# A change to a kernel

A Trainium2 kernel in Tile. Each change is traced through the code before it is run; then its result is given, and at the end why.

## The inputs

From the reference program:

~~~python
kernel_name = 'mk_conv_preact_d4_conv_nchw32_f53d75'
~~~

The reference program's inputs, by name, type and shape:

~~~text
x: float32 [8, 32, 256, 256]
L0_conv_w1: float32 [32, 32, 3, 3]
L0_conv_b1: float32 [32]
L0_conv_g1: float32 [32]
L0_conv_beta1: float32 [32]
L0_conv_w2: float32 [32, 32, 3, 3]
L0_conv_b2: float32 [32]
L0_conv_g2: float32 [32]
L0_conv_beta2: float32 [32]
L1_conv_t_grid: float32 [1, 256]
L1_conv_x_grid: float32 [1, 256]
L1_conv_wp1r: float32 [32, 32, 4]
L1_conv_wp1i: float32 [32, 32, 4]
L1_conv_wp2r: float32 [32, 32, 4]
L1_conv_wp2i: float32 [32, 32, 4]
L1_conv_wrr: float32 [32, 32, 4, 4]
L1_conv_wri: float32 [32, 32, 4, 4]
L2_conv_pn_g: float32 [32]
L2_conv_pn_b: float32 [32]
L2_conv_k1_ln_g: float32 [16]
L2_conv_k1_ln_b: float32 [16]
L2_conv_k1_ws: float32 [16, 128]
L2_conv_k1_wb: float32 [16, 16]
L2_conv_k1_bb: float32 [16]
L2_conv_k2_ln_g: float32 [16]
L2_conv_k2_ln_b: float32 [16]
L2_conv_k2_ws: float32 [16, 128]
L2_conv_k2_wb: float32 [16, 16]
L2_conv_k2_bb: float32 [16]
L2_conv_k3_ln_g: float32 [32]
L2_conv_k3_ln_b: float32 [32]
L2_conv_k3_ws: float32 [32, 256]
L2_conv_k3_wb: float32 [32, 32]
L2_conv_k3_bb: float32 [32]
L2_conv_k4_ln_g: float32 [32]
L2_conv_k4_ln_b: float32 [32]
L2_conv_k4_ws: float32 [32, 256]
L2_conv_k4_wb: float32 [32, 32]
L2_conv_k4_bb: float32 [32]
~~~

## The kernel

This version passes the check below. Parts that the changes do not touch are left out, as marked.

~~~python
import heapq
import math
from contextlib import ExitStack
import numpy as np
import concourse.bass as bass
import concourse.tile as tile
from concourse import mybir
from concourse._compat import with_exitstack
F32 = mybir.dt.float32
AF = mybir.ActivationFunctionType
ALU = mybir.AluOpType
AX = mybir.AxisListType
PSUM = bass.MemoryType.PSUM
DRAM = bass.MemoryType.DRAM
P = 128
NB = 8
NC = 32
# ... lines 18 to 20 left out
FD = 512
UN = 4 * FD
# ... lines 23 to 27 left out
NGRID = 8
# ... lines 29 to 35 left out
LOG_SET = "natural_log_exp_and_others"
# ... lines 37 to 42 left out
        self.stat = stat
        self.kept = {}
    def keep(self, name, pool=None):
        if name not in self.kept:
            src = self.ins[name]
            t = (pool or self.const).tile(list(src.shape), F32, name=f"k_{name}", tag=f"k_{name}", bufs=1)
            self.nc.sync.dma_start(t[:], src)
            if pool is not None:
                return t
            self.kept[name] = t
        return self.kept[name]
    def fill(self, name, value):
        if name not in self.kept:
            t = self.const.tile([P, 1], F32, name=f"f_{name}", tag=f"f_{name}")
            self.nc.gpsimd.memset(t[:], value)
            self.kept[name] = t
        return self.kept[name]
class Buf:
    def __init__(self, pool, shape, tag, bufs, late=0.0):
        self.pool, self.shape, self.tag, self.bufs, self.late = pool, shape, tag, bufs, late
        self.log = []
        self.users = 0
        self.held = False
        self.tile = None
    def __getitem__(self, key):
        return self.get()[key]
    def get(self):
        if self.tile is None:
            self.tile = self.pool.tile(self.shape, F32, name=self.tag, tag=self.tag, bufs=self.bufs)
        return self.tile
class Task:
    def __init__(self, rank, engine, took, fn, bufs, lag):
        self.rank, self.engine, self.took, self.fn, self.bufs, self.lag = rank, engine, took, fn, bufs, lag
        self.after = []
# ... lines 77 to 82 left out
        self.job = 0
    def add(self, engine, took, fn, reads=(), writes=(), sums=(), lag=None, lead=0.0):
        both = [(x, "r") for x in reads] + [(x, "w") for x in writes] + [(x, "s") for x in sums]
        both = [((x, None) if isinstance(x, Buf) else x, kind) for x, kind in both]
        bufs = list({id(x[0]): x[0] for x, _ in both}.values())
        task = Task((self.job - lead, len(self.tasks)), engine, took, fn, bufs, self.LAG if lag is None else lag)
        before = {}
        for (buf, part), kind in both:
            for other, p, k in buf.log:
                if (part is None or p is None or p == part) and (kind != k or kind == "w"):
                    before[id(other)] = other
            buf.log.append((task, part, kind))
        for other in before.values():
            if other is not task:
                other.after.append(task)
                task.left += 1
        for buf in bufs:
            if not buf.users and buf.tag is not None:
                turn = (self.job + buf.late, len(self.tasks))
                self.turns.setdefault(buf.tag, []).append((turn, id(buf)))
            buf.users += 1
        self.tasks.append(task)
# ... lines 105 to 110 left out
        count = 0
# ... lines 112 to 168 left out
        self.buf = buf
    def tile(self, shape, dtype, name, tag):
        return self.buf.get()
# ... lines 172 to 175 left out
    half = cx.stat.tile([P, n], F32, name="half", tag=f"half_{tag}", bufs=1)
# ... lines 177 to 179 left out
def combine_stats(cx, psum, mv, avg, eps, scale, bias, minus_mean=None):
# ... lines 181 to 194 left out
def flat(ap):
    return ap.rearrange("p a b -> p (a b)")
class Strip:
    def __init__(self, cx, plan, work, psum, wconv, bias, out, bn):
        self.cx, self.plan, self.work, self.psum = cx, plan, work, psum
        self.wconv, self.bias, self.out, self.bn = wconv, bias, out, bn
        self.gather, self.spread, self.halo = (cx.keep(n) for n in ("gather", "spread", "halo"))
# ... lines 202 to 206 left out
    def narrow(self, tag, bufs=1):
        return Buf(self.work, [P, FD], tag, bufs)
    @staticmethod
    def inner(pad, k, rows=UR, at=0):
        lo = 1 + UR * k + at
        return pad[:, lo : lo + rows, 1 : W + 1]
    def clear(self, pad):
        nc = self.cx.nc
        def go():
            nc.gpsimd.memset(pad[:, :, 0:1], 0.0)
            nc.gpsimd.memset(pad[:, :, W + 1 : W + 2], 0.0)
            nc.gpsimd.memset(pad[0:32, 0:1, :], 0.0)
            nc.gpsimd.memset(pad[96:128, RB + 1 : RB + 2, :], 0.0)
        self.plan.add("POOL", 2.0, go, [], [(pad, "border")])
    def norms(self, pn, sq, k):
        nc = self.cx.nc
        def go():
            for j in range(4):
                nc.tensor.matmul(
                    pn[32 * j : 32 * j + 32, :],
                    self.gather[:, k, :],
                    sq[:, j * FD : (j + 1) * FD],
                    start=k == 0,
                    stop=k == NU - 1,
                )
# ... lines 232 to 244 left out
        nc, plan = self.cx.nc, self.plan
# ... lines 246 to 270 left out
    def convolution(self, pad, b, k, w):
        nc, plan = self.cx.nc, self.plan
        acc = [Buf(self.psum, [P, 2, FD], "acc", 2) for _ in range(2)]
# ... lines 274 to 291 left out
            plan.add("PE", 3.6, lambda t=t: taps(range(3 * t, 3 * t + 3)), near + [w] * isinstance(w, Buf), acc)
# ... lines 293 to 312 left out
        for h in range(2):
# ... lines 314 to 319 left out
            plan.add(
                "DVE", 1.28,
                lambda pf=pf, h=h: nc.vector.tensor_tensor(
# ... lines 323 to 339 left out
    def cut(self, s, pn, lead=0.0):
        nc, plan = self.cx.nc, self.plan
# ... lines 342 to 349 left out
        nc, plan = self.cx.nc, self.plan
        w, p, z, f = (self.narrow(x) for x in ("w", "p", "z", "f"))
        act = lambda o, i, *a, **k: plan.add("ACT", 0.65, lambda: nc.scalar.activation(o[:], i[:], *a, **k), [i], [o])
        ts = lambda o, i, *a: plan.add("DVE", 0.4, lambda: nc.vector.tensor_scalar(o[:], i[:], *a), [i], [o])
        tt = lambda o, x, y, op: plan.add("DVE", 0.6, lambda: nc.vector.tensor_tensor(o[:], x[:], y[:], op), [x, y], [o])
        stt = lambda o, x, c, y, *ops: plan.add(
            "DVE", 0.6, lambda: nc.vector.scalar_tensor_tensor(o[:], x[:], c, y[:], *ops), [x, y], [o]
# ... lines 357 to 359 left out
        act(f, w, AF.Exp, scale=-0.5)
        act(w, w, AF.Exp, scale=0.5)
        ts(w, w, CLIP, None, ALU.min)
        act(p, w, AF.Ln, bias=1.0)
        act(z, w, AF.Ln, bias=1.0, scale=-1.0)
# ... lines 365 to 380 left out
    plan = strip.plan
# ... lines 382 to 384 left out
        for job in evenly(convs, prep):
# ... lines 386 to 390 left out
def first_pass(cx, x, v1):
# ... lines 392 to 395 left out
    with (
        cx.tc.tile_pool(name="padA", bufs=2) as padp,
        cx.tc.tile_pool(name="workA", bufs=2) as work,
        cx.tc.tile_pool(name="psA", bufs=2, space=PSUM) as psum,
    ):
        plan = Plan()
# ... lines 402 to 457 left out
def batch_norm(cx, bn, gamma, beta, tag):
    nc = cx.nc
    mv = cx.stat.tile([P, 2], F32, name="bmv", tag=f"bmv{tag}")
    nc.vector.bn_aggr(mv[:], bn[:])
    sb = cx.stat.tile([P, 2], F32, name="bsb", tag=f"bsb{tag}")
    with cx.tc.tile_pool(name=f"psBN{tag}", bufs=1, space=PSUM) as psum:
# ... lines 464 to 467 left out
def second_pass(cx, v1, sb, v2):
# ... lines 469 to 472 left out
    with (
        cx.tc.tile_pool(name="padB", bufs=2) as padp,
        cx.tc.tile_pool(name="workB", bufs=2) as work,
        cx.tc.tile_pool(name="psB", bufs=2, space=PSUM) as psum,
    ):
        plan = Plan()
# ... lines 479 to 523 left out
def third_pass(cx, v2, sb, x, x1):
    nc = cx.nc
    norms = cx.stat.tile([P, NB, 2], F32, name="norm1", tag="norm1")
    gather, spread = cx.keep("gather"), cx.keep("spread")
    sc, tb = sb[:, 0:1], sb[:, 1:2]
    with (
        cx.tc.tile_pool(name="workC", bufs=2) as work,
        cx.tc.tile_pool(name="psC", bufs=2, space=PSUM) as psum,
    ):
        plan = Plan()
        unit = lambda tag, bufs: Buf(work, [P, UN], tag, bufs)
        cols = lambda k: slice(k * UN, (k + 1) * UN)
        half = lambda h: slice(h * HF, (h + 1) * HF)
        def image(b):
            xin = x[b].rearrange("c (rb r) w -> rb c (r w)", rb=4)
            xout = x1[b].rearrange("c (rb r) w -> rb c (r w)", rb=4)
            gs = Buf(cx.stat, [P, 32, 6], "gs", 2)
            both = [Buf(psum, [P, FD], f"n{i}", 2) for i in range(2)]
            units = []
            def norms_of(sq, pn, k):
                def go():
                    for j in range(4):
                        nc.tensor.matmul(
                            pn[32 * j : 32 * j + 32, :],
                            gather[:, k, :],
                            sq[:, j * FD : (j + 1) * FD],
                            start=k == 0,
                            stop=k == NU - 1,
                        )
# ... lines 553 to 578 left out
                    "DVE", 0.5, lambda: nc.vector.tensor_scalar(o[:], i[:], *s), [i], [o], lead=1.0
                )
                tt = lambda o, i, j, op: plan.add(
                    "DVE", 0.6, lambda: nc.vector.tensor_tensor(o[:], i[:], j[:], op), [i, j], [o], lead=1.0
                )
                stt = lambda o, i, c, j, *ops: plan.add(
                    "DVE", 0.6, lambda: nc.vector.scalar_tensor_tensor(o[:], i[:], c, j[:], *ops), [i, j], [o], lead=1.0
# ... lines 586 to 609 left out
            def finish(k):
                v = units[k]
                xt = unit("xt", 6)
                plan.add("SP", 0.3, lambda: nc.sync.dma_start(xt[:], xin[:, :, cols(k)]), [], [xt], lag=16.0)
                for h in range(2):
                    pf = Buf(psum, [P, 2, FD], "f", 2)
                    def widen(pf=pf, h=h):
                        for t in range(2):
                            rows = slice(32 * (2 * h + t), 32 * (2 * h + t) + 32)
                            nc.tensor.matmul(pf[:, t, :], spread[rows, k, :], f[rows, :], start=True, stop=True)
                    plan.add("PE", 1.0, widen, [f], [pf])
                    plan.add(
                        "DVE", 1.28,
                        lambda pf=pf, h=h: nc.vector.tensor_tensor(v[:, half(h)], v[:, half(h)], flat(pf.get()), ALU.mult),
                        [pf], [(v, h)],
                    )
                plan.add("DVE", 2.29, lambda: nc.vector.tensor_tensor(xt[:], xt[:], v[:], ALU.add), [v], [xt])
                plan.add(
                    "DVE", 2.8,
                    lambda: [
                        nc.vector.bn_stats(gs[:, 4 * k + t, :], xt[:, t * FD : (t + 1) * FD]) for t in range(4)
                    ],
                    [xt], [(gs, k)],
                )
                plan.add("POOL", 1.0, lambda: nc.gpsimd.dma_start(xout[:, :, cols(k)], xt[:]), [xt], lag=16.0)
            def combine():
                mv = Buf(cx.stat, [P, 2], "mv", 2)
# ... lines 637 to 647 left out
        after = []
# ... lines 649 to 658 left out
def spread_norms(cx, norms):
# ... lines 660 to 662 left out
    with (
        cx.tc.tile_pool(name="spw", bufs=2) as work,
        cx.tc.tile_pool(name="spp", bufs=2, space=PSUM) as psum,
# ... lines 666 to 674 left out
def laplace_forward(cx, x1, norms, scratch):
    nc = cx.nc
    KP = NC * M1
    BL = 2 * FD
    with (
        cx.tc.tile_pool(name="g", bufs=1) as gp,
        cx.tc.tile_pool(name="wl", bufs=2) as work,
        cx.tc.tile_pool(name="pz", bufs=1, space=PSUM) as psum,
    ):
        plan = Plan()
# ... lines 685 to 698 left out
        acc = gp.tile([P, 2, NC, 2, M2], F32, name="racc", tag="racc")
        nc.vector.memset(acc[:], 0.0)
        two = lambda: Buf(psum, [P, 2, FD], "pz", 3)
        def poles(axis, blk):
            cols = slice(blk * BL, (blk + 1) * BL)
            wr, wi, den, tmp = (Buf(work, [P, BL], n, 2) for n in ("wr", "wi", "den", "tmp"))
            for t, part in ((wr, "r"), (wi, "i")):
                src = cx.ins[f"L1_conv_wp{axis + 1}{part}"].rearrange("(o i) k p -> o (i k p)", o=1)
# ... lines 707 to 723 left out
            for h in range(BL // FD):
# ... lines 725 to 748 left out
                part = lo // (4 * KP)
# ... lines 750 to 754 left out
        def channel(i):
            xs = Buf(work, [P, NB, W], "xs", 2)
# ... lines 757 to 763 left out
            zs = Buf(work, [P, 2, NC, NB, M1], "zs", 2)
            half = NB // 2
            for h in range(2):
                images = range(h * half, (h + 1) * half)
                def normed(images=images):
                    for b in images:
                        nc.scalar.activation(
                            xn[:, b, :], xs[:, b, 0:W:2], AF.Identity,
                            bias=norms[:, b, 1, i : i + 1], scale=norms[:, b, 0, i : i + 1],
                        )
# ... lines 774 to 809 left out
                plan.add("DVE", 0.4, lambda a=a, m=m: nc.vector.tensor_tensor(a, a, m[:], ALU.add), [m])
        jobs = [lambda a=a, k=k: poles(a, k) for a in range(2) for k in range(NC * KP // BL)]
        jobs += [lambda i=i: channel(i) for i in range(NC)]
        for job in jobs:
# ... lines 814 to 827 left out
def laplace_inverse(cx, x1, scratch, x2):
    nc = cx.nc
    BL = 4
    HK = NC // 2
    with (
        cx.tc.tile_pool(name="c1", bufs=1) as cp,
        cx.tc.tile_pool(name="e", bufs=2) as ep,
        cx.tc.tile_pool(name="wi", bufs=2) as work,
        cx.tc.tile_pool(name="pu", bufs=1, space=PSUM) as psum,
    ):
# ... lines 838 to 845 left out
        for c in range(2):
            for h in range(2):
                for b in range(NB):
                    src = scratch[c][b * M1 : (b + 1) * M1].rearrange("p (h k q) -> h k p q", h=2, q=M2)
# ... lines 850 to 859 left out
        st = cp.tile([P, NB, NC, 6], F32, name="st2", tag="st2")
        plan = Plan()
        es = {}
        def exponentials(blk):
# ... lines 864 to 867 left out
            at = lambda j: blk * BL + j
# ... lines 869 to 890 left out
                        "DVE", 1.2, lambda a=a, k=k: nc.vector.tensor_tensor(a[:], a[:], k[:], ALU.subtract), [k], [a]
# ... lines 892 to 911 left out
        def channel(i):
            blk, j = divmod(i, BL)
            ea, eb, ex = es[blk]
            xt = Buf(work, [P, NB, 2 * W], "xt", 3)
# ... lines 916 to 960 left out
def row_norms(cx, pool, psum, st):
# ... lines 962 to 994 left out
    mv = pool.tile([P, 2, NB], F32, name="rn_mv", tag="rn_mv")
# ... lines 996 to 1003 left out
CHAINS = ((-3.5, 4), (0.5, 4))
# ... lines 1005 to 1008 left out
B_OT, B_DT, B_SG, B_E, B_EN = 1, 2, 1, 5, 3
class Kan:
    def __init__(self, cx, k, pool, center, size, whole=False):
        nc = cx.nc
        self.size, self.center, self.whole = size, center, whole
        self.w = cx.keep(f"kw{k}", pool)
        vec = cx.keep(f"kv{k}", pool)
        self.bias = vec[:, 2:3]
        self.off = pool.tile([P, len(CHAINS) + 1], F32, name="off", tag=f"off{k}")
        for d, (c, _) in enumerate(CHAINS):
            nc.vector.tensor_scalar(self.off[:, d : d + 1], vec[:, 1:2], 1.75, -c, ALU.mult, ALU.add)
        nc.vector.tensor_scalar(self.off[:, -1:], vec[:, 1:2], 3.5, None, ALU.mult)
        self.spread = cx.keep(f"kg{k}", pool)
        nc.vector.tensor_scalar(self.spread[:], self.spread[:], 1.75, None, ALU.mult)
        for c, m in CHAINS:
            for e in range(1, m):
                j = int(c + 3.5) + e
                nc.vector.tensor_scalar(
                    self.w[:, j, :], self.w[:, j, :], math.exp(-2 * e * c - e * e), None, ALU.mult
                )
class Mixer:
    def __init__(self, cx, plan, work, psum, cp):
        self.cx, self.plan, self.work, self.psum = cx, plan, work, psum
# ... lines 1032 to 1037 stand in the diff
        nc, plan, work = self.cx.nc, self.plan, self.work
        gather = self.gather[size]
        sq = Buf(work, [P, 4, FD], "lsq", 1)
        xc = Buf(work, [P, 4, FD], "xc", 2)
        rs = Buf(work, [P, FD], "lrs", 2)
        half = lambda t, h: t[:, 2 * h : 2 * h + 2].rearrange("p i n -> p (i n)")
        def centre(pc, h):
            for j in range(1 if whole else 4):
                for t in range(2):
                    i = 2 * h + t
                    rows = slice(32 * i, 32 * i + 32)
                    if whole:
                        nc.tensor.matmul(pc[:, t, :], center[:], src[:, i * FD : (i + 1) * FD], start=True, stop=True)
                    else:
                        nc.tensor.matmul(
                            pc[32 * j : 32 * j + 32, t, :],
                            center[rows, :],
# ... lines 1055 to 1081 left out
        for h in range(2):
            pr = self.two(L_R)
            plan.add("PE", 1.2, lambda pr=pr, h=h: widen(pr, h), [rs], [pr], lead=LEAD)
            plan.add(
                "DVE", 1.28,
                lambda pr=pr, h=h: nc.vector.tensor_tensor(half(xc, h), half(xc, h), flat(pr.get()), ALU.mult),
                [pr], [(xc, h)], lead=LEAD,
            )
        return xc
    def front(self, kan, src):
        nc, plan, work = self.cx.nc, self.plan, self.work
        es = [Buf(work, [P, UN], "e", B_E) for _ in range(len(CHAINS) + 1)]
        xs = self.normed(src, kan.center, kan.size, 0.0, kan.spread, kan.whole)
        def square(d):
            exp = d == len(CHAINS)
            nc.scalar.activation(
                es[d][:], xs[:].rearrange("p i n -> p (i n)"), AF.Exp if exp else AF.Square,
                bias=kan.off[:, d : d + 1], scale=2.0 if exp else 1.0,
            )
# ... lines 1101 to 1132 stand in the diff
            add(kan.w[:, order(d, 0), :], es[d])
        last = dict(enumerate(es))
        def follow(d, e):
            n = Buf(work, [P, UN], "en", B_EN)
            prev = last[d]
            plan.add(
                "DVE", 2.29,
                lambda: nc.vector.scalar_tensor_tensor(n[:], es[-1][:], BIG, prev[:], ALU.min, ALU.mult),
                [es[-1], prev], [n],
            )
# ... lines 1143 to 1152 stand in the diff
        basis(1)
        for e in range(2, 4):
            follow(0, e)
# ... lines 1156 to 1174 stand in the diff
        cx.tc.tile_pool(name="io", bufs=2) as io,
# ... lines 1176 to 1193 stand in the diff
        for i in range(4):
# ... lines 1195 to 1211 stand in the diff
                (lambda t, i=i: t[32 * i : 32 * i + 32].rearrange("c (h w) -> c h w", w=W), src[i]) for i in range(4)
            ]
        def turned(dr, k):
            src = dr.rearrange("h c (i k w) -> k h c i w", i=4, w=W)[k]
            return [
                (lambda t, j=j, r=r: t[32 * j : 32 * j + 32].rearrange("c (i r w) -> r c i w", i=4, w=W)[r], src[2 * j + r])
                for j in range(4) for r in range(2)
            ]
        def load_rows(dr, name, b, k, tag, bufs, how):
            t = unit(io, tag, bufs)
            load([(lambda o=o: o(t), i) for o, i in how(dr[b], k)], [mem[name, b]], [t])
            return t
        scaled = {}
        def image_norm(b, k):
            if k == 0:
                scaled[b] = Buf(work, [P, NC], "cs", 2)
                plan.add(
                    "DVE", 0.2,
                    lambda: nc.vector.tensor_scalar(scaled[b][:], center[32][:], norms[:, b, 0:1], None, ALU.mult),
                    [], [scaled[b]],
                )
            xin = x2[b].rearrange("c (rb r) w -> rb c (r w)", rb=4)
# ... lines 1234 to 1240 stand in the diff
                    y[:], xs[:].rearrange("p i n -> p (i n)"), pn[:, 0:1], pn[:, 1:2], ALU.mult, ALU.add
                ),
                [xs], [y],
            )
            put = lambda dr, name, t: store(
# ... lines 1246 to 1260 stand in the diff
            at = lambda dr: dr[b][:, ch : ch + 16, k * UN : (k + 1) * UN].rearrange("h c q -> c h q")
            y, sg = unit(io, "yt", 2), unit(io, "st", 2)
            load([(lambda: y[:], at(ydr))], [mem["y", b]], [y])
            dmas = []
            for j in range(4):
                for i in range(4):
                    src = sdr[b][:, ch + 4 * i : ch + 4 * i + 4, k * UN + j * FD : k * UN + (j + 1) * FD]
                    dmas.append(
                        (lambda i=i, j=j: sg[32 * j : 32 * j + 32, i * FD : (i + 1) * FD], src.rearrange("h c q -> c h q"))
                    )
            load(dmas, [mem["s", b]], [sg])
            es = mixer.front(kans[1], y)
            acc = mixer.back(kans[1], es, sg)
            out = unit(io, "ot", B_OT)
            evacuate(acc, out, kans[1].bias)
            store([(at(adr), lambda: out[:])], [out], [(mem["a", b], (hf, k))])
        def along_rows(b, k):
            n = UN // 2
            tiles = []
            for dr, name, tag in ((ydr, "y", "yt"), (sdr, "s", "st")):
                t = Buf(io, [P, UN // P, 2, 64], tag, 2)
                src = dr[b].rearrange("h (c s) (k w) -> s (h c) k w", s=2, w=64)
# ... lines 1283 to 1288 left out
            order = [unit(io, "dt", B_DT), unit(work, "sg", B_SG)]
            def turn(t, px, h):
                for blk in range(8):
                    nc.tensor.transpose(
                        px[:, blk // 4, blk % 4 * P : blk % 4 * P + P],
                        t[:, 8 * h + blk].rearrange("p s c -> p (s c)"),
                        ident[:],
                    )
            for w in range(2):
                for h in range(2):
                    px = mixer.two(L_X1 if w else L_X0)
                    plan.add("PE", 1.0, lambda px=px, h=h, t=tiles[w]: turn(t, px, h), [tiles[w]], [px])
                    copy = nc.scalar.copy if w else nc.vector.tensor_copy
                    plan.add(
                        "ACT" if w else "DVE", 1.15 if w else 1.25,
                        lambda px=px, h=h, o=order[w], copy=copy: copy(o[:, half(h)], flat(px.get())),
                        [px], [(order[w], h)],
# ... lines 1306 to 1312 stand in the diff
            def turn_back(pd, g):
                for c in range(2):
                    to = pd.get()[:, c].rearrange("p (j i r) -> p j i r", j=4, i=4)
                    for i in range(4):
                        lo = i * FD + (2 * g + c) * P
                        nc.tensor.transpose(to[:, :, i, :], dc[:, lo : lo + P], ident[:])
            def ordered(pd, g, c, s):
                src = pd.get()[:, c].rearrange("p (j w s c) -> p s j w c", j=4, s=2, c=8)
                dst = ot.get().rearrange("p s (j k w c) -> p s k j w c", j=4, k=4, c=8)
                nc.vector.tensor_copy(dst[:, s, 2 * g + c], src[:, s])
            for g in range(2):
                pd = mixer.two(L_D)
                plan.add("PE", 1.2, lambda pd=pd, g=g: turn_back(pd, g), [dc], [pd])
                for c in range(2):
                    for s in range(2):
                        plan.add(
                            "DVE", 0.4, lambda pd=pd, g=g, c=c, s=s: ordered(pd, g, c, s), [pd], [(ot, (g, c, s))]
                        )
            dst = ddr[b].rearrange("h (c s) q -> s (h c) q", s=2)
            store(
# ... lines 1333 to 1344 stand in the diff
            zs[b, k] = at
        def fourth(b, k):
# ... lines 1347 to 1379 stand in the diff
                    lambda: combine_stats(
                        cx, View(pm), mv.get(), cx.keep("avg_gn"), GN_EPS, out_norms[:, b, 0:1], out_norms[:, b, 1:2]
                    ),
                    [mv], [pm],
                )
# ... lines 1385 to 1391 stand in the diff
            for k in range(1, n):
                jobs += [lambda k=k: third(b, k), lambda k=k: fourth(b, k - 1)]
            return jobs + [lambda: fourth(b, n - 1)]
        timed = []
        for b in range(NB):
            for at, some in ((b - 1 - SKEW, norm(b)), (b, maps12(b)), (b + 1 + SKEW, maps34(b))):
                timed += [(at + (i + 0.5) / len(some), len(timed) + i, job) for i, job in enumerate(some)]
        jobs = [job for _, _, job in sorted(timed)]
        for job in jobs:
            job()
            plan.job += 1
# ... lines 1403 to 1410 stand in the diff
    pairs = ((1, 1, 128, 1), (1, 0, 64, 2), (1, -1, 32, 4), (0, 1, 16, 8))
    with (
        cx.tc.tile_pool(name="cb", bufs=1) as cp,
        cx.tc.tile_pool(name="wp", bufs=2) as work,
        cx.tc.tile_pool(name="pp", bufs=8, space=PSUM) as psum,
    ):
        ident = cx.keep("ident", cp)
        mats = cp.tile([P, 9, P], F32, name="mats", tag="mats")
# ... lines 1419 to 1429 stand in the diff
            mean = vecs[:, 1, b : b + 1]
            edge = lambda rows, shape: mean[rows].unsqueeze(2).to_broadcast(shape)
            lo, hi = k * R - 1, k * R + R + 1
            a, z = max(lo, 0), min(hi, RB)
            nc.sync.dma_start(raw[:, a - lo : z - lo, 1 : W + 1], rows[:, a:z, :])
            if k == 0:
                nc.sync.dma_start(raw[32:128, 0, 1 : W + 1], rows[0:96, RB - 1, :])
                nc.gpsimd.tensor_copy(raw[0:32, 0:1, 1 : W + 1], edge(slice(0, 32), [32, 1, W]))
            if hi > RB:
                nc.sync.dma_start(raw[0:96, R + 1, 1 : W + 1], rows[32:128, 0, :])
                nc.gpsimd.tensor_copy(raw[96:128, R + 1 : R + 2, 1 : W + 1], edge(slice(96, 128), [32, 1, W]))
            for c in (0, W + 1):
                nc.gpsimd.tensor_copy(raw[:, :, c : c + 1], edge(slice(None), [P, R + 2, 1]))
            acc = [psum.tile([P, FD], F32, name="acc", tag="acc") for _ in range(4)]
            def add(m, rhs):
                for j in range(4):
                    for i in range(4):
                        part = slice(32 * i, 32 * i + 32)
                        nc.tensor.matmul(
                            acc[i][32 * j : 32 * j + 32, :],
                            mats[part, m, part],
                            rhs[part, 2 * j : 2 * j + 2, :],
                            start=m == 0,
                            stop=m == len(weights) - 1,
                        )
            def code(t):
                dy, dx, _, _ = pairs[t]
# ... lines 1457 to 1460 left out
                nc.vector.tensor_tensor(
                    d, raw[:, r0 + dy : R + 1 + dy, c0 + dx : c1 + dx], raw[:, r0 : R + 1, c0:c1], ALU.subtract
                )
                nc.scalar.activation(d, d, AF.Sigmoid, scale=vecs[:, 0, b : b + 1])
                if t == 0:
                    add(0, raw[:, 1 : R + 1, 1 : W + 1])
                add(2 * t + 1, s[:, 1 : R + 1, 1 : W + 1])
# ... lines 1468 to 1478 stand in the diff
                    nc.sync.dma_start(dst[:, :, at : at + FD], o[32 * j : 32 * j + 32])
            return [lambda t=t: code(t) for t in range(4)], finish
        finish = lambda: None
        with cx.tc.manual_schedule():
            for b in range(NB):
                for k in range(RB // R):
                    steps, after = unit(b, k)
                    for i, step in enumerate(steps):
                        step()
                        if i == 0:
                            finish()
                    finish = after
            finish()
@with_exitstack
def layers(ctx: ExitStack, tc: tile.TileContext, ins, out):
    const = ctx.enter_context(tc.tile_pool(name="const", bufs=1))
    stat = ctx.enter_context(tc.tile_pool(name="stat", bufs=1))
    dram = ctx.enter_context(tc.tile_pool(name="dram", bufs=1, space=DRAM))
    cx = Ctx(tc, ins, const, stat)
    image = lambda name, shape: [dram.tile(shape, F32, name=f"{name}{b}", tag=f"{name}{b}") for b in range(NB)]
    whole = lambda name: dram.tile([NB, NC, H, W], F32, name=name, tag=name)
    vec = cx.keep("vec0")
    x1 = whole("x1")
    with tc.tile_pool(name="l0", bufs=1) as cx.layer0:
        v1, v2 = image("v1_", [P, NPIX]), image("v2_", [P, NPIX])
        for n in ("gather", "spread", "halo"):
            cx.kept[n] = cx.keep(n, cx.layer0)
# ... lines 1506 to 1509 left out
        norms = third_pass(cx, v2, sb, ins["x"], x1)
    tc.strict_bb_all_engine_barrier()
    scratch = dram.tile([2, NB * M1, NC * M2], F32, name="res1", tag="res1")
    x2 = whole("x2")
    laplace_forward(cx, x1, spread_norms(cx, norms), scratch)
    norms = laplace_inverse(cx, x1, scratch, x2)
# ... lines 1516 to 1524 stand in the diff
    same = lambda key: (key[:, None] == key[None, :]).astype(f)
    ch = p % 32
    out = {"ident": np.eye(P, dtype=f)}
# ... lines 1528 to 1539 stand in the diff
    out["quarter"] = np.full((P, P), 0.25, f)
    out["pick"] = (ch[:, None] == np.arange(32)[None, :]).astype(f)
    gather = np.zeros((P, 8, 32), f)
    for t in range(8):
        gather[p, t, 4 * t + p // 32] = 1.0
    out["gather"] = gather
    out["spread"] = np.tile(gather.transpose(2, 1, 0), (4, 1, 1))
# ... lines 1547 to 1555 left out
    out["mask_k"] = (p[:, None] % 64 // M1 == np.arange(NC // 2)[None, :]).astype(f)
# ... lines 1557 to 1561 left out
    for rows, cols in where:
        out[np.ix_(rows, range(blocks.shape[0]), cols)] = blocks.transpose(1, 0, 2)
    return out
def _laid_out(a):
# ... lines 1566 to 1580 left out
    both = np.stack([np.stack([re, im], axis=3), np.stack([im, re], axis=3)], axis=2)
# ... lines 1582 to 1589 left out
    for k, (feat, block) in feature.items():
        ws, wb = a[f"L2_conv_k{k}_ws"], a[f"L2_conv_k{k}_wb"]
        o, i = wb.shape
        mats = np.concatenate([ws.reshape(o, i, NGRID).transpose(2, 1, 0), wb.T[None]], axis=0)
        where = []
        for blk in range(P // i):
            rows = np.flatnonzero(block == blk)
            where.append(rows[np.argsort(feat[rows])])
        whole = _block_diagonal(mats, [(r, r) for r in where])
        out[f"kw{k}"] = np.concatenate([whole[r : r + 32, :, r : r + 32] for r in range(0, P, 32)])
        vec = np.stack([a[f"L2_conv_k{k}_{n}"] for n in ("ln_g", "ln_b", "bb")], axis=1)
        out[f"kv{k}"] = vec[feat]
# ... lines 1602 to 1609 stand in the diff
    import concourse.bacc as bacc
    from concourse.bass_utils import run_bass_kernel_spmd
    arrays = {k: np.ascontiguousarray(v) for k, v in _laid_out({k: np.asarray(v) for k, v in inputs.items()}).items()}
    arrays.update(_constants())
    nc = bacc.Bacc("TRN2", target_bir_lowering=False, num_devices=1)
    ins = {k: nc.dram_tensor(f"in_{k}", v.shape, F32, kind="ExternalInput").ap() for k, v in arrays.items()}
    out = nc.dram_tensor("out_0", (NB, NC, H, W), F32, kind="ExternalOutput").ap()
# ... lines 1617 to 1620 left out
~~~

## The check

Each version is built for the chip and then run in the instruction-level simulator with its race detector on. The run must end, and the outputs must be finite and agree with the reference within bounds. A version can fail by a data race, a semaphore race, a deadlock, NaN or inf, wrong values, a read of memory that it has not written, or a refusal by the build. The simulator fills memory that was never written with NaN and refuses most reads of bytes that still belong to an earlier tile. Tile gives a tile its slot at its first write; tiles of one tag take their slots in the order in which the code first writes them, while other ready work may be reordered; a deadlock over slots is found when the kernel is built. The race detector takes semaphore waits and drains, with what follows from them, as order. Queue order serves between TensorE's matmuls and transposes, except in the row-tile case below; on another engine it does not order a compute instruction's write after an earlier compute instruction's read, whatever the distance. It also counts as data races, when nothing orders them, two engines on one PSUM bank and 32-partition quadrant, reads included; two matmuls from different row tiles of one tiling mode into one bank and quadrant; and two Pool instructions in which different Q7 cores both read or both write the same 16 partitions, the cores being counted from each operand's start partition. A wait on an engine's compute instruction covers its earlier compute instructions. Most reads of SBUF or PSUM bytes last written under another tensor's name are refused, padding included.

## Change 1, to the kernel above

~~~diff
--- before.py
+++ after.py
@@ -1032,6 +1032,7 @@
         self.gather = {n: cx.keep(f"gather{n}", cp) for n in (16, 32)}
         self.spread = cx.keep("spread32", cp)
         self.eps = cx.fill("ln_eps", LN_EPS)
+        self.silu_c = cx.keep("kws2", cp)
     def two(self, late=0.0):
         return Buf(self.psum, [P, 2, FD], "q", 2, late)
     def normed(self, src, center, size, bias, spread, whole=False):
@@ -1101,32 +1102,36 @@
         for d in (0, len(CHAINS)) + tuple(range(1, len(CHAINS))):
             plan.add("ACT", 1.95, lambda d=d: square(d), [xs], [es[d]], lead=LEAD2)
         return es
-    def back(self, kan, es, silu, extra=(), whole=None, turned=False):
+    def back(self, kan, es, silu, extra=(), windows=False):
         nc, plan, work = self.cx.nc, self.plan, self.work
-        acc = [Buf(self.psum, [P, FD], "acc", 4) for _ in range(4)]
+        acc = [Buf(self.psum, [P, 2, FD], "acc", 2) for _ in range(2)]
         count = [0]
         total = NGRID + 1 + len(extra)
-        def product(w, rhs, full):
-            for a in range(4):
-                for c in range(4):
-                    i, j = (a, c) if full and turned else (c, a)
-                    out = slice(32 * i, 32 * i + 32)
-                    rows = slice(None) if full else out
-                    bank, to = (j, i) if full and not turned else (i, j)
-                    cols = slice(j * FD, (j + 1) * FD)
+        def product(w, rhs):
+            for j in range(4):
+                for i in range(4):
+                    part = slice(32 * i, 32 * i + 32)
                     nc.tensor.matmul(
-                        acc[bank][32 * to : 32 * to + 32, :],
-                        w[rows, out] if w.shape[-1] == P else w[rows, :],
-                        rhs[rows, cols] if rhs.shape[-1] == UN else rhs[rows, :],
+                        acc[i // 2][32 * j : 32 * j + 32, i % 2, :],
+                        w[part, part] if w.shape[-1] == P else w[part, :],
+                        rhs[part, j * FD : (j + 1) * FD],
                         start=count[0] == 0,
                         stop=count[0] == total - 1,
                     )
             count[0] += 1
-        def add(w, buf, full=False):
-            plan.add(
-                "PE", 3.8 if full else 1.1,
-                lambda: product(w[:], buf[:], full), [buf] + [w] * isinstance(w, Buf), sums=acc,
-            )
+        def add(w, buf):
+            plan.add("PE", 1.15, lambda: product(w[:], buf[:]), [buf], sums=acc)
+        def silu_of_windows():
+            for i in range(4):
+                for j in range(4):
+                    nc.tensor.matmul(
+                        acc[i // 2][32 * j : 32 * j + 32, i % 2, :],
+                        self.silu_c[:, 32 * i : 32 * i + 32],
+                        silu[:, j * FD : (j + 1) * FD],
+                        start=count[0] == 0,
+                        stop=count[0] == total - 1,
+                    )
+            count[0] += 1
         order = lambda d, e: int(CHAINS[d][0] + 3.5) + e
         def basis(d):
             plan.add("ACT", 1.91, lambda: nc.scalar.activation(es[d][:], es[d][:], AF.Exp, scale=-1.0), [], [es[d]])
@@ -1143,10 +1148,10 @@
             last[d] = n
             add(kan.w[:, order(d, e), :], n)
         basis(0)
-        if whole is None:
+        if windows:
+            plan.add("PE", 3.7, silu_of_windows, [silu], sums=acc)
+        else:
             add(kan.w[:, NGRID, :], silu)
-        else:
-            add(whole[:], silu, True)
         for w, rhs in extra:
             add(w, rhs)
         follow(0, 1)
@@ -1156,19 +1161,19 @@
         for e in range(1, 4):
             follow(1, e)
         return acc
-    def silu(self, src, out):
+    def silu(self, *pairs):
         nc, plan = self.cx.nc, self.plan
-        plan.add("DVE", 1.25, lambda: nc.vector.tensor_scalar(out[:], src[:], -40.0, None, ALU.max), [src], [out])
-        act = lambda *a, **k: plan.add(
-            "ACT", 1.91, lambda: nc.scalar.activation(out[:], out[:], *a, **k), [], [out]
-        )
-        act(AF.Exp, scale=-1.0)
-        act(AF.Ln, bias=1.0)
-        act(AF.Exp, scale=-1.0)
-        plan.add("DVE", 2.29, lambda: nc.vector.tensor_tensor(out[:], out[:], src[:], ALU.mult), [src], [out])
+        def go():
+            for src, out in pairs:
+                nc.scalar.activation(out[:], src[:], AF.Sigmoid)
+            nc.scalar.preload_act_table_set(LOG_SET)
+        plan.add("ACT", 2.56 + 1.92 * len(pairs), go, [p[0] for p in pairs], [p[1] for p in pairs])
+        for src, out in pairs:
+            plan.add("DVE", 2.29, lambda out=out, src=src: nc.vector.tensor_tensor(out[:], out[:], src[:], ALU.mult), [src], [out])
 def mixing(cx, x2, norms, x3, ydr, sdr, adr, ddr):
     nc = cx.nc
     out_norms = cx.stat.tile([P, NB, 2], F32, name="norm3", tag="norm3")
+    out_bias = cx.stat.tile([P, NB], F32, name="bias3", tag="bias3")
     nc.scalar.preload_act_table_set(LOG_SET)
     with (
         cx.tc.tile_pool(name="cm", bufs=1) as cp,
@@ -1176,18 +1181,16 @@
         cx.tc.tile_pool(name="wm", bufs=2) as work,
         cx.tc.tile_pool(name="pm", bufs=1, space=PSUM) as psum,
     ):
-        center = {n: cx.keep(f"center_{n}", cp) for n in (16, 32, "c")}
+        center = {n: cx.keep(f"center_{n}", cp) for n in (16, 32, "c", "full32")}
         kans = {
-            k: Kan(cx, k, cp, center[c], n, c == "c") for k, n, c in ((1, 16, 16), (2, 16, "c"), (3, 32, 32), (4, 32, 32))
+            k: Kan(cx, k, cp, center[c], n, isinstance(c, str))
+            for k, n, c in ((1, 16, 16), (2, 16, "c"), (3, 32, 32), (4, 32, "full32"))
         }
-        silu_c, silu_4 = cx.keep("kws2", cp), cx.keep("kws4", cp)
-        ident, eye = cx.keep("ident", cp), cx.keep("eye", cp)
-        ones = cp.tile([P, 1], F32, name="ones", tag="ones")
-        nc.vector.memset(ones[:], 1.0)
+        ident = cx.keep("ident", cp)
         pn = cx.keep("pn", cp)
-        vecs = cp.tile([P, 3, NB], F32, name="vecs", tag="vecs")
+        vecs = cp.tile([P, 2, NB], F32, name="vecs", tag="vecs")
         nc.vector.tensor_scalar(vecs[:, 0, :], norms[:, :, 0], 1.0, None, ALU.add)
-        nc.vector.tensor_scalar(vecs[:, 1, :], norms[:, :, 1], kans[4].bias, None, ALU.add)
+        nc.vector.tensor_scalar(out_bias[:], norms[:, :, 1], kans[4].bias, None, ALU.add)
         pb = psum.tile([P, 2, FD], F32, name="pb", tag="q", bufs=2)
         nb = cp.tile([P, NB], F32, name="nb", tag="nb")
         nc.vector.tensor_copy(nb[:], norms[:, :, 1])
@@ -1195,17 +1198,17 @@
             nc.tensor.matmul(
                 pb[32 * i : 32 * i + 32, 0, :NB], center[32][:32, :], nb[:32, :], start=True, stop=True
             )
-        nc.vector.tensor_copy(vecs[:, 2, :], pb[:, 0, :NB])
+        nc.vector.tensor_copy(vecs[:, 1, :], pb[:, 0, :NB])
         plan = Plan()
         mixer = Mixer(cx, plan, work, psum, cp)
         unit = lambda pool, tag, bufs, late=0.0: Buf(pool, [P, UN], tag, bufs, late)
         half = lambda h: slice(h * HF, (h + 1) * HF)
         mem = {(n, b): Buf(None, None, None, 0) for n in "ysad" for b in range(NB)}
-        LOAD, STORE = 10.0, 8.0
+        LOAD, STORE = 12.0, 14.0
         def load(dmas, reads, bufs):
             plan.add("SP", 0.55 * len(dmas), lambda: [nc.sync.dma_start(o(), i) for o, i in dmas], reads, bufs, lag=LOAD)
         def store(dmas, bufs, writes):
-            plan.add("SP", 0.55 * len(dmas), lambda: [nc.sync.dma_start(o, i()) for o, i in dmas], bufs, writes, lag=STORE)
+            plan.add("POOL", 1.0 * len(dmas), lambda: [nc.gpsimd.dma_start(o, i()) for o, i in dmas], bufs, writes, lag=STORE)
         def by_row(dr, k):
             src = dr.rearrange("h c (i k w) -> k i c h w", i=4, w=W)[k]
             return [
@@ -1234,7 +1237,7 @@
             xt = unit(io, "xt", 2)
             load([(lambda: xt[:], xin[:, :, k * UN : (k + 1) * UN])], [], [xt])
             y, sg = unit(io, "yt", 2, L_Y), unit(io, "st", 2, L_Y)
-            xs = mixer.normed(xt, scaled[b], 32, vecs[:, 2, b : b + 1], mixer.spread)
+            xs = mixer.normed(xt, scaled[b], 32, vecs[:, 1, b : b + 1], mixer.spread)
             plan.add(
                 "DVE", 1.25,
                 lambda: nc.vector.tensor_scalar(
@@ -1246,15 +1249,21 @@
                 [(i, lambda o=o: o(t)) for o, i in turned(dr[b], k)], [t], [(mem[name, b], k)]
             )
             put(ydr, "y", y)
-            mixer.silu(y, sg)
-            put(sdr, "s", sg)
+            waiting.append((y, sg, lambda: put(sdr, "s", sg)))
+            if len(waiting) == 2:
+                silus()
+        waiting = []
+        def silus(*others):
+            mixer.silu(*(w[:2] for w in waiting), *others)
+            for _, _, put in waiting:
+                put()
+            waiting.clear()
         def evacuate(acc, out, bias):
-            for i in range(4):
-                c = slice(i * FD, (i + 1) * FD)
+            for h in range(2):
                 plan.add(
-                    "ACT", 0.65,
-                    lambda i=i, c=c: nc.scalar.activation(out[:, c], acc[i][:], AF.Identity, bias=bias),
-                    [acc[i]], [(out, i)], lead=0.5,
+                    "ACT", 1.11,
+                    lambda h=h: nc.scalar.activation(out[:, half(h)], flat(acc[h].get()), AF.Identity, bias=bias),
+                    [acc[h]], [(out, h)], lead=0.5,
                 )
         def down_columns(b, hf, k):
             ch = hf * 16
@@ -1306,7 +1315,7 @@
                     )
                 if w == 0:
                     es = mixer.front(kans[2], order[0])
-            acc = mixer.back(kans[2], es, order[1], whole=silu_c, turned=True)
+            acc = mixer.back(kans[2], es, order[1], windows=True)
             dc = unit(work, "en", B_EN)
             evacuate(acc, dc, kans[2].bias)
             ot = Buf(io, [P, 2, n], "ot", B_OT)
@@ -1333,12 +1342,12 @@
                 [(dst[s][:, k * n : (k + 1) * n], lambda s=s: ot[:, s, :]) for s in range(2)],
                 [ot], [(mem["d", b], k)],
             )
-        gs, diag, zs = {}, {}, {}
+        gs, zs = {}, {}
         def third(b, k):
-            y = load_rows(ydr, "y", b, k, "yt", 2, by_row)
-            sg = load_rows(sdr, "s", b, k, "st", 2, turned)
-            at = load_rows(adr, "a", b, k, "at", 2, turned)
-            dt = load_rows(ddr, "d", b, k, "dt", B_DT, turned)
+            y = load_rows(ydr, "y", b, k, "yt", 2, turned)
+            sg = load_rows(sdr, "s", b, k, "st", 2, by_row)
+            at = load_rows(adr, "a", b, k, "at", 2, by_row)
+            dt = load_rows(ddr, "d", b, k, "dt", B_DT, by_row)
             es = mixer.front(kans[3], y)
             acc = mixer.back(kans[3], es, sg, [(ident[:], at), (ident[:], dt)])
             evacuate(acc, at, kans[3].bias)
@@ -1347,33 +1356,35 @@
             cols = slice(k * UN, (k + 1) * UN)
             z = zs.pop((b, k))
             if k == 0:
-                diag[b] = Buf(work, [P, NC], "diag", 2)
-                plan.add(
-                    "DVE", 0.2,
-                    lambda: nc.vector.tensor_scalar(diag[b][:], eye[:], vecs[:, 1, b : b + 1], None, ALU.mult),
-                    [], [diag[b]],
-                )
                 gs[b] = Buf(cx.stat, [P, 32, 6], "gs", 2)
             xt = unit(io, "xt", 2)
             load([(lambda: xt[:], x2[b].rearrange("c (rb r) w -> rb c (r w)", rb=4)[:, :, cols])], [], [xt])
             sg = unit(work, "sg", B_SG)
-            mixer.silu(z, sg)
+            silus((z, sg))
             es = mixer.front(kans[4], z)
-            offset = Buf(None, None, None, 0)
-            offset.get = lambda: ones[:].to_broadcast([P, FD])
-            acc = mixer.back(kans[4], es, sg, [(diag[b], offset)], whole=silu_4)
-            def finish(i):
-                c = slice(i * FD, (i + 1) * FD)
-                nc.vector.scalar_tensor_tensor(
-                    xt[:, c], xt[:, c], vecs[:, 0, b : b + 1], acc[i][:], ALU.mult, ALU.add
-                )
-                nc.vector.bn_stats(gs[b][:, 4 * k + i, :], xt[:, c])
-            for i in range(4):
-                plan.add("DVE", 1.45, lambda i=i: finish(i), [acc[i]], [(xt, i), (gs[b], (k, i))])
+            acc = mixer.back(kans[4], es, sg)
+            for h in range(2):
+                plan.add(
+                    "DVE", 1.25,
+                    lambda h=h: nc.vector.scalar_tensor_tensor(
+                        xt[:, half(h)], xt[:, half(h)], vecs[:, 0, b : b + 1], flat(acc[h].get()), ALU.mult, ALU.add
+                    ),
+                    [acc[h]], [(xt, h)], lead=0.5,
+                )
+                plan.add(
+                    "DVE", 1.4,
+                    lambda h=h: [
+                        nc.vector.bn_stats(gs[b][:, 4 * k + i, :], xt[:, i * FD : (i + 1) * FD]) for i in (2 * h, 2 * h + 1)
+                    ],
+                    [(xt, h)], [(gs[b], (k, h))],
+                )
             store([(x3[b][:, cols], lambda: xt[:])], [xt], [])
             if k == NPIX // UN - 1:
                 mv = Buf(cx.stat, [P, 2], "mv", 2)
-                plan.add("DVE", 1.0, lambda: nc.vector.bn_aggr(mv[:], gs[b][:]), [gs[b]], [mv])
+                def whole():
+                    nc.vector.bn_aggr(mv[:], gs[b][:])
+                    nc.vector.tensor_tensor(mv[:, 0:1], mv[:, 0:1], out_bias[:, b : b + 1], ALU.add)
+                plan.add("DVE", 1.1, whole, [gs[b]], [mv])
                 pm = mixer.two(3.0)
                 plan.add(
                     "DVE", 4.0,
@@ -1385,7 +1396,7 @@
         norm = lambda b: [lambda k=k: image_norm(b, k) for k in range(NPIX // UN)]
         def maps12(b):
             jobs = [lambda hf=hf, k=k: down_columns(b, hf, k) for hf in range(2) for k in range(4)]
-            return jobs + [lambda k=k: along_rows(b, k) for k in range(8)]
+            return [j for k, job in enumerate(jobs) for j in (job, lambda k=k: along_rows(b, k))]
         def maps34(b):
             n = NPIX // UN
             jobs = [lambda: third(b, 0)]
@@ -1403,8 +1414,8 @@
         cx.keep("avg_gn")
         with cx.tc.manual_schedule():
             plan.issue()
-    return out_norms
-def binary_pattern(cx, x3, norms, out):
+    return out_norms, out_bias
+def binary_pattern(cx, x3, norms, bias, out):
     nc = cx.nc
     R = 8
     n = R * W
@@ -1419,11 +1430,12 @@
         weights = [1.0] + [w / 255.0 for _, _, near, far in pairs for w in (near, -far)]
         for m, w in enumerate(weights):
             nc.vector.tensor_scalar(mats[:, m, :], ident[:], w, None, ALU.mult)
-        rest = cx.fill("rest", sum(p[3] for p in pairs) / 255.0)
-        vecs = cp.tile([P, 2, NB], F32, name="vecs", tag="vecs")
+        vecs = cp.tile([P, 3, NB], F32, name="vecs", tag="vecs")
         nc.vector.tensor_scalar(vecs[:, 0, :], norms[:, :, 0], 10.0, None, ALU.mult)
         nc.vector.reciprocal(vecs[:, 1, :], norms[:, :, 0])
         nc.vector.scalar_tensor_tensor(vecs[:, 1, :], vecs[:, 1, :], -1.0, norms[:, :, 1], ALU.mult, ALU.mult)
+        nc.vector.tensor_tensor(vecs[:, 1, :], vecs[:, 1, :], bias[:], ALU.subtract)
+        nc.vector.tensor_scalar(vecs[:, 2, :], bias[:], sum(p[3] for p in pairs) / 255.0, None, ALU.add)
         def unit(b, k):
             rows = x3[b].rearrange("p (r w) -> p r w", w=W)
             raw = work.tile([P, R + 2, W + 2], F32, name="raw", tag="raw", bufs=3)
@@ -1468,11 +1480,12 @@
                 add(2 * t + 2, s[:, 1 - dy : R + 1 - dy, 1 - dx : W + 1 - dx])
             def finish():
                 o = work.tile([P, 4, FD], F32, name="o", tag="o")
+                rest = vecs[:, 2, b : b + 1]
                 for i in range(4):
                     if i % 2:
-                        nc.vector.tensor_scalar(o[:, i, :], acc[i][:], rest[:], None, ALU.add)
+                        nc.vector.tensor_scalar(o[:, i, :], acc[i][:], rest, None, ALU.add)
                     else:
-                        nc.scalar.activation(o[:, i, :], acc[i][:], AF.Identity, bias=rest[:])
+                        nc.scalar.activation(o[:, i, :], acc[i][:], AF.Identity, bias=rest)
                 dst = out[b].rearrange("c (i r) w -> c i (r w)", i=4)
                 for j in range(4):
                     at = k * n + j * FD
@@ -1516,9 +1529,9 @@
     tc.strict_bb_all_engine_barrier()
     x3 = image("x3_", [P, NPIX])
     rows = [8, NC, 32 * W]
-    norms = mixing(cx, x2, norms, x3, *(image(n, rows) for n in ("y_", "s_", "a_", "d_")))
+    norms, bias = mixing(cx, x2, norms, x3, *(image(n, rows) for n in ("y_", "s_", "a_", "d_")))
     tc.strict_bb_all_engine_barrier()
-    binary_pattern(cx, x3, norms, out)
+    binary_pattern(cx, x3, norms, bias, out)
 def _constants():
     p = np.arange(P)
     f = np.float32
@@ -1528,12 +1541,13 @@
     for size in (16, 32):
         center = np.eye(P, dtype=f) - same(p // size) / f(size)
         out[f"center_{size}"] = np.concatenate([center[r : r + 32, r : r + 32] for r in range(0, P, 32)])
+        if size == 32:
+            out["center_full32"] = center
         if size == 16:
             out["center_c"] = center[p // 8 % 8 * 16 + p // 64 * 8 + p % 8]
         to = (p[:, None] // size == np.arange(32)[None, :]).astype(f)
         out[f"gather{size}"] = to / f(size)
     out["spread32"] = np.tile((p[:, None] // 32 == np.arange(32)[None, :]).astype(f).T, (4, 1))
-    out["eye"] = np.tile(np.eye(32, dtype=f), (4, 1))
     out["avg_gn"] = same(ch // 2) / f(8)
     out["avg_bn"] = same(ch) / f(4)
     out["avg_all"] = np.full((P, P), 1.0 / P, f)
@@ -1602,8 +1616,6 @@
         out[f"kg{k}"] = np.tile(np.where(p[None, :] // i == np.arange(32)[:, None], vec[feat, 0][None], 0), (4, 1))
         if k == 2:
             out["kws2"] = np.ascontiguousarray(whole[p // 8 % 8 * 16 + p // 64 * 8 + p % 8, NGRID])
-        if k == 4:
-            out["kws4"] = np.ascontiguousarray(whole[:, NGRID])
     out["pn"] = np.tile(np.stack([a["L2_conv_pn_g"], a["L2_conv_pn_b"]], axis=1), (4, 1))
     return out
 def kernel(**inputs):
~~~

### Trace

1. Hunks in order.
- `Mixer.__init__`: keeps `kws2` in `cp` as `self.silu_c`.
- `back`: `acc` becomes two PSUM bufs [P,2,FD], tag "acc", 2 slots; `product` loses the full and turned forms; new `silu_of_windows`.
- `back` tail: `windows` picks the silu product.
- `silu`: takes pairs, Sigmoid on ScalarE, reloads `LOG_SET`, multiplies on VectorE.
- `mixing` head: new `out_bias`, `center_full32`; kan 4 becomes `whole`; `vecs` shrinks to [P,2,NB].
- `store` moves from `nc.sync` to `nc.gpsimd`.
- `image_norm`: silu deferred through `waiting`; tags "yt", "st" (2 slots each).
- `evacuate`: two activations of 1024 columns.
- `third`: `by_row` and `turned` swap; `fourth`: bias matmul dropped, `silus((z, sg))`.
- `maps12`: interleaves `down_columns` and `along_rows`.
- `binary_pattern`, `layers`, constants: bias carried onward.

2. PSUM space in "pm". Tag "acc" was 4 x 1 bank and is now 2 x 2 banks; "q" is 2 x 2 banks. The growth is zero. In `product`, row tile i writes `acc[i // 2][..., i % 2, :]`, so i = 0..3 gives four distinct banks, and j picks the quadrant. Different row tiles never meet in one bank. Each matmul output is 512 fp32, one bank. `start=count[0] == 0` falls once per bank and quadrant, since every (i, j) pair owns its own region.

3. `silu_of_windows` uses 128-row operands into the same regions as the 32-row products. The old turned form had `i, j = (a, c)`, `bank, to = (i, j)`, weight columns `out`, input columns j. The new loop gives the same bank i, quadrant j, columns and order. `kws2` is loaded once by the `keep` in `Mixer.__init__`, before any plan task.

4. `evacuate`: `flat(acc[h].get())` is 1024 columns holding banks 2h and 2h+1, written to `half(h)`. With UN = 2048 and two halves this matches the old `out[:, i*FD:(i+1)*FD]` from `acc[i]`. `third_pass` reads a `flat` PSUM pair on VectorE; for ScalarE, the Trainium skill page "Advanced Engine Details and Errata" states that trn2 reads several banks in one instruction.

5. Layouts of maps 3 and 4. Is the swap of loaders consistent? Call `by_row` layout R: partition (i, c), column (h, w), with h = 2j + r in column block j. `turned` layout T: partition (j, c), column (i, r, w), h = 2j + r. `product` maps input quadrant i, block j to bank i, quadrant j, which turns R into T and T into R.
- Old: y in R, non-whole centring turns it to T, so `es` is T, matching `sg`, `at`, `dt` in T; z comes out in R. In `fourth`, centring turned z to T, the product gave R, and the full unturned silu kept R.
- `xt` holds partition (rb, c); `image_norm` centres it (turning) and stores with `turned`, so `xt` is R.
- New: y in T, centred to R, matching `sg`, `at`, `dt` in R; z comes out in T. In `fourth`, `whole` centring with the block-diagonal `center_full32` keeps T; `es` and `sg` are both T; the product gives R, matching `xt`.
The chain closes on both maps. Lines 1055 to 1081 of `normed` are left out; kan 2 is the existing user of `whole`.

6. Bias algebra. x3 now lacks a per-partition constant `out_bias[:, b]`. `bn_aggr` gives per-partition mean and variance; the mean gains the bias, and the variance is unchanged by a constant shift. In `binary_pattern` differences cancel the bias, and the padding value `vecs[:, 1]` loses it. The output: `weights[0]` = 1.0 multiplies `raw`, the others multiply sigmoids, so adding the bias once in `rest` restores it. The halo rows cross partitions by 32, which needs the bias equal across rb for one channel: `kv4` is `vec[feat]`, and the old `diag` used `eye` rows i into bank i, quadrant j, taking the bias by channel. `rest` is indexed on output partition (j, c), again by channel. How `norms` is laid out is in lines left out; the `nb[:32, :]` matmul serves all four quadrants from the first, which treats it as equal across quadrants. `out_bias` lives in `stat`, is written before the plan, and outlives the barrier.

7. Deferred silu and slots. `image_norm` appends (y, sg); the pair is served either when two wait or by the next `fourth`. `plan.add` registers a buf's turn at first use, so the deferred `sg` takes its "st" turn at the flush. The y buffer holds a "yt" slot until then. Can the two "yt" slots block? With one y waiting, intervening jobs (`down_columns`, `along_rows`, `third`) each use one "yt" buf and release it, cycling through the other slot, provided a freed slot is reusable out of rotation. When a second `image_norm` arrives, both are flushed at once in that job, needing two "st" slots. The turn is `self.job + buf.late` with `L_Y`, whose value is left out: a late y may take its turn after bufs of following jobs, which do not depend on it. The flush in `fourth` needs one "st" plus "sg" (B_SG = 1) together; earlier "sg" holders are earlier jobs. If `L_Y` is late for that "st", the joint Sigmoid task, which also gates `fourth`'s `sg`, waits for a later job's "st" turn; that later job needs "acc", whose next turn belongs to this `fourth`, which needs `sg`. A later load only needs its slot written for the turn to pass, and with 2 slots the deferred `sg` needs one of them free: one later holder is tolerable, two would close a cycle. The pair flush needs both slots, but gates no "acc" user ahead of those later jobs. The planner lines 105 to 168 that decide this are left out.

8. Is anything left in `waiting`? `norm(b)` has as many jobs as units (8, from `gs` of 32 = 4 x 8). For b = 0 no `fourth` runs yet, so pairs flush evenly: 8 jobs, 4 flushes. For middle images a `fourth` may break parity, leaving the last y of image b waiting. Readers of `mem["s", b]` start at time b + 0.5/16, while the last norm job stands at b - SKEW - 0.5/8. `maps34(b')` covers time b'+1+SKEW onward with `fourth` jobs every 1/8, and `norm(b+1)` begins at b - SKEW + 0.5/8. A flush therefore arrives within about 1/8 of the last norm job, by b - SKEW + 1/16 at the latest. For b = 7 the flush comes from `fourth` alone. A missing store before the first read needs SKEW under about 1/32; its value is left out. For b = 7, `fourth` jobs run continuously past time 7 - SKEW.

9. Activation tables. Sigmoid sits in another set than Exp and Ln; the Trainium skill page "ScalarE: Activation LUTs" says the back end places loads before activations that need them. The preload follows in the same task. Sigmoid times `src` is finite, so dropping the -40 clamp brings no inf.

10. Stores on GpSimd read SBUF and write DRAM with no cast, which is legal. The strided `turned` pieces are 32 partitions x 4 runs; `third_pass` already issues GpSimd stores. Tile supplies the waits between store and later load through the DRAM tiles. SBUF: `center_full32` adds 512 bytes per partition while `kws4`, `eye`, `diag` go.

11. Weighing. Layouts, banks and bias algebra agree on the printed lines. The riskiest new access is the deferred `sdr` store against the `mem["s", b]` loads, closed by `if len(waiting) == 2: silus()` and `silus((z, sg))`. The remaining possibility is a slot cycle on "yt" or "st" from step 7, which no printed line forces. The forecast is a pass, with deadlock at build the leading alternative.

Verdict before the run: it passes the check (chance of passing: 62 in 100).

### Result

The version passed the check.

## Why change 1 passed

A near version failed with a data race:

~~~text
PsumBankConflict: PSUM bank conflict (core 0): PE WRITE(acc_36796) and the earlier PE WRITE(acc_36796) both use PSUM bank 5, partitions 0-31, and nothing orders them: the earlier instruction is PE instruction #25417 and engine PE is only synchronized with PE instructions through #25398. PSUM collision: two Tensor Engine matmuls from different row tiles (stationary operands at SBUF partitions 64 and 0, tiling mode 32x32) write the same PSUM bank quadrant (partitions 0-31 and 0-31) without ordering. The PE array runs different row tiles of one tiling mode concurrently; on trn2 this is NRT error 1004 (PSUM_COLLISION) at 4 or more fp32 columns per matmul and silently wrong sums at 1-2 columns.
[cut]
~~~

From that version to this one (the hunks that bear on the fault; 2 others are left out):

~~~diff
--- before.py
+++ after.py
@@ -1123,16 +1123,13 @@
             plan.add("PE", 1.15, lambda: product(w[:], buf[:]), [buf], sums=acc)
         def silu_of_windows():
-            for o in range(2):
+            for i in range(4):
                 for j in range(4):
-                    for r in range(4):
-                        i = 2 * (r % 2) + (o + r // 2) % 2
-                        part = slice(32 * r, 32 * r + 32)
-                        nc.tensor.matmul(
-                            acc[i // 2][32 * j : 32 * j + 32, i % 2, :],
-                            self.silu_c[part, i % 2, :],
-                            silu[part, j * FD : (j + 1) * FD],
-                            start=count[0] == 0 and o == 0,
-                            stop=count[0] == total - 1 and o == 1,
-                        )
+                    nc.tensor.matmul(
+                        acc[i // 2][32 * j : 32 * j + 32, i % 2, :],
+                        self.silu_c[:, 32 * i : 32 * i + 32],
+                        silu[:, j * FD : (j + 1) * FD],
+                        start=count[0] == 0,
+                        stop=count[0] == total - 1,
+                    )
             count[0] += 1
         order = lambda d, e: int(CHAINS[d][0] + 3.5) + e
@@ -1619,6 +1616,5 @@
         out[f"kg{k}"] = np.tile(np.where(p[None, :] // i == np.arange(32)[:, None], vec[feat, 0][None], 0), (4, 1))
         if k == 2:
-            silu = whole[p // 8 % 8 * 16 + p // 64 * 8 + p % 8, NGRID].reshape(4, 32, 4, 32)
-            out["kws2"] = np.concatenate([silu[r][:, 2 * (r % 2) : 2 * (r % 2) + 2] for r in range(4)])
+            out["kws2"] = np.ascontiguousarray(whole[p // 8 % 8 * 16 + p // 64 * 8 + p % 8, NGRID])
     out["pn"] = np.tile(np.stack([a["L2_conv_pn_g"], a["L2_conv_pn_b"]], axis=1), (4, 1))
     return out
~~~

The weakest place was `silu_of_windows`, which sums into the same `acc` banks as the 32-row `product` matmuls. The deciding rule is in the message and in the Trainium skill page "PSUM — Partial Sum Buffer", which agree: two matmuls from different row tiles of one tiling mode must not write one bank and quadrant unordered, and queue order does not order them.

The near version sliced operands by `part` and chose the bank with `i = 2 * (r % 2) + (o + r // 2) % 2`. For `o = 0`, r = 0..3 gives i = 0, 2, 1, 3; for `o = 1` it gives 1, 3, 0, 2. Each bank is thus written from two row tiles 64 partitions apart. The first clash in the loop is likely i = 1, j = 0: r = 2, then r = 0. That fits partitions 64 and 0 and quadrant 0-31 in the message.

The passing lines `self.silu_c[:, 32 * i : 32 * i + 32]` and `silu[:, j * FD : (j + 1) * FD]` span all 128 partitions, so there is one row tile; `kws2` keeps its full layout to match. `product` ties `part` i to bank i. Mixing 128-row and 32-row matmuls in one bank on a chip: not run.

The trace in hindsight. The forecast was right. Steps 2 and 5 held: row tile i owns bank i in `product`, and the layouts chain. Step 3 saw the 128-row operands but closed on a match with the old form, without testing row tiles, and step 11 ranked the deferred `sdr` store as riskiest. Step 8's "`fourth` jobs every 1/8" is false: they stand at positions 2, 4, ..., 14, 15 of 16, so the gap between images is 3/16, which loosens its bound for b = 7. Steps 5 to 8 rested on left-out lines (`normed`, `norms`, `L_Y`, the planner, `SKEW`). The pass settles the slot cycle at the build, and the `waiting` flush and the bias algebra in the simulator.

To carry over. When a change adds matmuls to a PSUM accumulation fed by 32-row tiles, tabulate row tile against bank and quadrant over every trip of the loop, outer index included. Within one tiling mode, a bank and quadrant written from two row tiles needs a wait or an explicit drain between the writes.
